# A change to a kernel

A Trainium2 kernel in raw Bass. Each change is traced through the code before it is run; then its result is given, and at the end why.

## The inputs

From the reference program:

~~~python
kernel_name = 'mk_prb_d1_jaxref_r4_3e92ba'
~~~

The reference program's inputs, by name, type and shape:

~~~text
L0_attn_u: float32 [16, 1024, 256]
L0_attn_in_proj_w: float32 [1156, 256]
L0_attn_conv_w: float32 [640, 4]
L0_attn_conv_b: float32 [640]
L0_attn_dt_bias: float32 [4]
L0_attn_A_log: float32 [4]
L0_attn_D: float32 [4]
L0_attn_x_norm_w: float32 [256]
L0_attn_x_norm_b: float32 [256]
L0_attn_rms_w: float32 [512]
L0_attn_out_proj_w: float32 [256, 512]
L0_ffn_w_gate: float32 [704, 256]
L0_ffn_w_up: float32 [704, 256]
L0_ffn_w_down: float32 [256, 704]
~~~

## The kernel

This version passes the check below. Parts that the changes do not touch are left out, as marked.

~~~python
from contextlib import ExitStack
import concourse.bass as bass
from concourse import mybir
F32 = mybir.dt.float32
F32R = mybir.dt.float32r
U32 = mybir.dt.uint32
ALU = mybir.AluOpType
ACT = mybir.ActivationFunctionType
AX = mybir.AxisListType
P = 128
TILES = 4
BLOCK = P * TILES
HALVES = 2
TAPS = 4
FP4 = 16
EPS = 1e-5
ROUND = 1.5 * 2.0 ** 22
EXPONENT = 0x7F800000
JUST_BELOW = 1.0 - 2.0 ** -24
SIXTH = 1.0 / 6.0
class Place:
    def __init__(self, seq, off):
        self.seq, self.off = seq, off
    def count(self, per, extra):
        return self.seq * (HALVES * per) + (self.off * per + extra)
    def plus(self, n):
        return Place(self.seq, self.off + n)
class Signal:
    def __init__(self, sem, per, unit=1):
        self.sem, self.per, self.unit = sem, per, unit
        self.credit = per * unit
    def at(self, place, n=None):
        n = self.per - 1 if n is None else n
        return self.sem, place.count(self.per * self.unit, (self.per + n + 1) * self.unit)
class Banks:
    def __init__(self, filled, setup, jobs):
        self.filled_sem = filled
        self.slot, self.per = {}, [0] * len(filled)
        self.order = [[name for name, b in jobs if b == bank] for bank in range(len(filled))]
        self.read_by = {}
        for name, bank in jobs:
# ... lines 42 to 44 left out
        self.before = list(self.per)
        self.setup = []
        for bank in setup:
# ... lines 48 to 51 left out
    def of(self, *name):
        return self.slot[name][0]
    def filled(self, place, *name):
        b, i = self.slot[name]
        return self.filled_sem[b], place.count(self.per[b], self.before[b] + i + 1)
    def emptied(self, place, *name):
        b, i = self.slot[name]
        signal, ahead, n = self.read_by[self.order[b][i - 1]]
        return signal.at(place.plus(ahead - (i == 0)), n)
    def setup_filled(self, n):
        b, i = self.setup[n]
        return self.filled_sem[b], i + 1
def build(nc, u, in_proj_w, conv_w, conv_b, dt_bias, A_log, D_skip, x_norm_w, x_norm_b, rms_w,
          out_proj_w, w_gate, w_up, w_down, out):
    SEQS, LEN, DIM = u.shape
    INNER = out_proj_w.shape[1]
    HEADS = A_log.shape[0]
    FF = w_gate.shape[0]
    CONV = conv_w.shape[0]
    STATE = (CONV - INNER) // 2
    KT = DIM // P
    ZT = INNER // P
    XT = CONV // P
    assert LEN == HALVES * BLOCK and INNER == HEADS * P and HEADS == ZT and 2 * STATE == P
    MT = ZT + XT + 1
    DT0 = INNER + CONV
    FT = -(-FF // P)
    FR = FF - (FT - 1) * P
    FH = FF // 2
    WB = DIM // FP4
    HB = FF // FP4
    u_rows = u.rearrange("s (f t p) d -> s f p t d", p=P, t=TILES)
    out_rows = out.rearrange("s (f t p) d -> s f p t d", p=P, t=TILES)
    with ExitStack() as ctx:
        def sb(name, shape, dt=F32):
            return ctx.enter_context(nc.sbuf_tensor(name, shape, dt))
        def sem(name):
            return ctx.enter_context(nc.semaphore(name))
# ... lines 90 to 97 left out
        after = sb("after", [P, P])
# ... lines 99 to 122 left out
        xn = xv[:, :].rearrange("p (t d) -> p t d", t=TILES)
# ... lines 124 to 127 left out
        xqt = [sb("xqt_hi", [P, KT, BLOCK], F32R), sb("xqt_lo", [P, KT, BLOCK], F32R)]
# ... lines 129 to 142 left out
        before = sb("before", [P, XT, TAPS - 1])
# ... lines 144 to 167 left out
        WBLOCKS = (2 * FT * DIM + 2 * FF) // FP4
        wamax, wrs = xdt_flat[:, 0:WBLOCKS], xdt_flat[:, WBLOCKS:2 * WBLOCKS]
        assert 2 * DIM + INNER <= 2 * HEADS * P and 2 * WBLOCKS <= 2 * HEADS * P
        banks = [ctx.enter_context(nc.psum_tensor(f"bank{b}", [P, 512], F32)) for b in range(8)]
        jobs, turns = [], [0, 1, 2, 3, 4, 5, 6, 7]
        def job(*name):
            jobs.append((name, turns[0]))
            turns.append(turns.pop(0))
        def ffn_jobs(t):
            for j in range(2):
                job("gate", t, j)
                job("up", t, j)
        job("dt")
        x_order = [XT - 1] + list(range(ZT))
# ... lines 182 to 186 left out
        ffn_jobs(0)
        for m in range(ZT):
            job("z", m)
        job("xtok", 0)
        job("score", 0)
        for t in range(TILES):
            if t < TILES - 1:
                ffn_jobs(t + 1)
            if t == TILES - 2:
                own = [turns.pop(0) for k in range(KT)]
                for k in range(KT):
                    jobs.append((("next", "u", k), own[k]))
            if t == TILES - 1:
                for k in range(KT):
                    jobs.append((("next", "q", k), own[k]))
            if t < TILES - 1:
                job("xtok", t + 1)
                job("score", t + 1)
            job("y", t)
            job("state", t)
            if t:
                job("sumsq", t - 1)
                job("out", t - 1)
            job("ht", t, 0)
            job("ht", t, 1)
        job("sumsq", TILES - 1)
        job("out", TILES - 1)
        a_in, a_out = 0, MT * DIM
        a_gate = a_out + 2 * INNER
        a_up = a_gate + FT * DIM
        a_down = a_up + FT * DIM
        a_end = a_down + 2 * FF
        raw_in = arena[:, a_in:a_out].rearrange("p (m d) -> p m d", m=MT)
        raw_out = arena[:, a_out:a_gate].rearrange("p (m d) -> p m d", m=2)
        raw_gate = arena[:, a_gate:a_up].rearrange("p (m d) -> p m d", m=FT)
        raw_up = arena[:, a_up:a_down].rearrange("p (m d) -> p m d", m=FT)
        raw_down = arena[:, a_down:a_end].rearrange("p (m d) -> p m d", m=2)
        raw_q = arena[:, a_gate:a_end]
        scratch = both[:, :]
        assert a_end <= 4 * part and max(a_end - a_gate, MT * DIM) <= (XT + ZT) * BLOCK
        moves = []
        for k in range(KT):
            for m0 in range(0, MT, 4):
                ms = range(m0, min(m0 + 4, MT))
                n = (min(m0 * P + 4 * P, DT0 + HEADS)) - m0 * P
                moves.append(([raw_in[:, m, k * P:(k + 1) * P] for m in ms], n, P,
                              (win_hi[:, k, m0 * P:m0 * P + n], win_lo[:, k, m0 * P:m0 * P + n])))
            for raw, c0 in ((raw_gate, 0), (raw_up, FF)):
                for m0 in range(0, FT, 4):
                    ms = range(m0, min(m0 + 4, FT))
                    n = min(m0 * P + 4 * P, FF) - m0 * P
                    moves.append(([raw[:, m, k * P:(k + 1) * P] for m in ms], n, P,
                                  (wgu_hi[:, k, c0 + m0 * P:c0 + m0 * P + n], wgu_lo[:, k, c0 + m0 * P:c0 + m0 * P + n])))
        for k0 in range(0, ZT, 2):
            moves.append(([raw_out[:, m, k * P:(k + 1) * P] for k in (k0, k0 + 1) for m in range(2)],
                          2 * DIM, P, (wout_t[:, k0:k0 + 2, :].rearrange("p k d -> p (k d)"),)))
        for k0 in range(0, FT, 1):
            w = P if k0 < FT - 1 else FR
            moves.append(([raw_down[:, m, k0 * P:k0 * P + w] for m in range(2)], DIM, w,
                          (wdown_t[0:w, k0, :],)))
        readers, reads = [], [0, 0]
        for n, (_, _, _, dst) in enumerate(moves):
            e = 0 if len(dst) == 2 else n % 2
            reads[e] += 1
            readers.append((e, reads[e]))
        bank = Banks([sem(f"bank{b}_filled") for b in range(8)],
                     [n % 8 for n in range(len(moves) + 1)], jobs)
        def signal(name, per, unit=1):
            return Signal(sem(name), per, unit)
# ... lines 256 to 283 left out
        xqt_done = signal("xqt_done", KT)
# ... lines 285 to 311 left out
        xqt_hi_done = signal("xqt_hi_done", KT)
# ... lines 313 to 330 left out
        xq_done = signal("xq_done", 1)
# ... lines 332 to 342 left out
        bank.read_by = {("dt",): (dtr_done, 0, 0)}
# ... lines 344 to 358 left out
        def blocks(eng, body):
            with eng.Fori(0, SEQS - 1) as seq:
                for half_ in range(HALVES):
                    body(Place(seq, half_), half_, True)
            for half_ in range(HALVES):
                body(Place(SEQS - 1, half_), half_, half_ < HALVES - 1)
        def tap_of(at, n, j):
            group = groups[n > groups[0][-1]]
            return tap_done.at(at, group[0] * (TAPS - 1) + len(group) * j + n - group[0])
# ... lines 368 to 370 left out
        def _(sp):
            for s in (loaded, stored, c_moved):
                sp.sem_inc(s.sem, s.credit)
            sp.dma_start(u_in[:, 0], u_rows[0, 0]).then_inc(loaded.sem, 16)
            sp.wait_ge(zeros_done, 1)
            sp.dma_start(raw_gate[:, 0:FT - 1], w_gate[0:(FT - 1) * P, :].rearrange("(m p) d -> p m d", p=P)).then_inc(weights_in, 16)
            sp.dma_start(raw_gate[0:FR, FT - 1], w_gate[(FT - 1) * P:FF, :]).then_inc(weights_in, 16)
            sp.dma_start(raw_up[:, 0:FT - 1], w_up[0:(FT - 1) * P, :].rearrange("(m p) d -> p m d", p=P)).then_inc(weights_in, 16)
            sp.dma_start(raw_up[0:FR, FT - 1], w_up[(FT - 1) * P:FF, :]).then_inc(weights_in, 16)
            sp.dma_start(raw_down, w_down.rearrange("(m p) d -> p m d", p=P)).then_inc(weights_in, 16)
            sp.dma_start(raw_in[:, 0:MT - 1], in_proj_w[0:DT0, :].rearrange("(m p) d -> p m d", p=P)).then_inc(weights_in, 16)
            sp.dma_start(raw_in[0:HEADS, MT - 1], in_proj_w[DT0:DT0 + HEADS, :]).then_inc(weights_in, 16)
            sp.dma_start(raw_out, out_proj_w.rearrange("(m p) d -> p m d", p=P)).then_inc(weights_in, 16)
            def body(at, h, more):
                if more:
                    nxt = at.plus(1)
                    sp.wait_ge(*stored.at(at.plus(-1)))
                    sp.sem_inc(waited, 1)
                    src = u_rows[at.seq, 1] if h == 0 else u_rows[at.seq + 1, 0]
                    sp.dma_start(u_in[:, (h + 1) % 2], src).then_inc(loaded.sem, 16)
                sp.wait_ge(*xc_done.at(at, 0))
                sp.sem_inc(waited, 1)
                sp.wait_ge(*ce_done.at(at.plus(-1)))
                sp.sem_inc(waited, 1)
                sp.wait_ge(*bank.filled(at.plus(-1), "score", TILES - 1))
                sp.dma_start(ct[:, :], xc[STATE:P, XT - 1, :]).then_inc(c_moved.sem, 16)
                sp.wait_ge(*out_done.at(at))
                sp.sem_inc(waited, 1)
                sp.dma_start(out_rows[at.seq, h], u_in[:, h]).then_inc(stored.sem, 16)
            blocks(sp, body)
            sp.wait_ge(*stored.at(Place(SEQS - 1, 1)))
        @blk.tensor
        def _(pe):
# ... lines 404 to 419 left out
            pe.wait_ge(moved[0], reads[0] + 1)
            def turn(at, name, source, ready):
                for k in range(KT):
                    pe.wait_ge(*ready.at(at))
                    pe.wait_ge(*bank.emptied(at.plus(-1), "next", name, k))
                    for t in range(TILES):
                        mm = nc.tensor.transpose(banks[bank.of("next", name, k)][:, t * P:(t + 1) * P],
                                                 source[:, t, k * P:(k + 1) * P], ident[:, :])
                    mm.then_inc(bank.filled_sem[bank.of("next", name, k)], 1)
            def thrice(w_hi, w_lo, x):
                return [(k, wt, part_) for k in range(KT) for wt, part_ in ((w_hi, x[0]), (w_lo, x[0]), (w_hi, x[1]))]
            def in_proj(at, name, col, m):
                b = bank.of(name, m)
                pe.wait_ge(*bank.emptied(at, name, m))
                for n, (k, wt, x) in enumerate(thrice(win_hi, win_lo, u2t)):
                    mm = nc.tensor.matmul(banks[b][:, :], wt[:, k, col:col + P], x[:, k, :],
                                          start=(n == 0), stop=(n == 3 * KT - 1))
                mm.then_inc(bank.filled_sem[b], 1)
            def ffn_up(at, t):
                for j in range(2):
                    for name, c0 in (("gate", j * FH), ("up", FF + j * FH)):
                        b = bank.of(name, t, j)
                        pe.wait_ge(*bank.emptied(at, name, t, j))
                        for n, (k, wt, x) in enumerate(thrice(wgu_hi, wgu_lo, xqt)):
                            mm = nc.tensor.matmul(banks[b][:, 0:FH], x[:, k, t * P:(t + 1) * P],
                                                  wt[:, k, c0:c0 + FH], start=(n == 0), stop=(n == 3 * KT - 1))
                        mm.then_inc(bank.filled_sem[b], 1)
            turn(start, "u", u2n, u2n_done)
            turn(start, "q", xn, xq_done)
            def body(at, h, more):
# ... lines 450 to 459 left out
                for t in range(TILES):
# ... lines 461 to 467 left out
                    nc.tensor.matmul(banks[b][0:STATE, :], ones[:, 0:STATE], rows, start=True, stop=True).then_inc(bank.filled_sem[b], 1)
                pe.wait_ge(*xqt_done.at(at))
                ffn_up(at, 0)
                for m in range(ZT):
                    in_proj(at, "z", m * P, m)
                def scan_in(t):
                    cols = slice(t * P, (t + 1) * P)
                    b = bank.of("xtok", t)
                    pe.wait_ge(*xc_done.at(at))
                    pe.wait_ge(*bank.emptied(at, "xtok", t))
                    for m in range(ZT):
                        mm = nc.tensor.transpose(banks[b][:, m * P:(m + 1) * P], xc[:, m, cols], ident[:, :])
                    mm.then_inc(bank.filled_sem[b], 1)
                    b = bank.of("score", t)
                    pe.wait_ge(*c_moved.at(at))
                    pe.wait_ge(*bank.emptied(at, "score", t))
                    nc.tensor.transpose(banks[b][:, 0:P], xc[:, XT - 1, cols], ident[:, :])
                    nc.tensor.matmul(banks[b][:, P:2 * P], xc[0:STATE, XT - 1, cols], ct[:, cols],
                                     start=True, stop=True).then_inc(bank.filled_sem[b], 1)
                def scan_out(t):
                    first = h == 0 and t == 0
                    b = bank.of("y", t)
                    pe.wait_ge(*xdt_done.at(at, t))
                    pe.wait_ge(*att_done.at(at, t))
                    if not first:
                        pe.wait_ge(*ce_done.at(at, t))
                        pe.wait_ge(*state_done.at(*((at, t - 1) if t else (at.plus(-1), TILES - 1))))
                    pe.wait_ge(*bank.emptied(at, "y", t))
                    for m in range(HEADS):
                        mm = nc.tensor.matmul(banks[b][:, m * P:(m + 1) * P], xdt[:, t % 2, m], att[:, t % 2, m],
                                              start=True, stop=first)
                        if not first:
                            mm = nc.tensor.matmul(banks[b][:, m * P:(m + 1) * P], state[:, t % 2, m], ce[:, t % 2, m],
                                                  start=False, stop=True)
                    mm.then_inc(bank.filled_sem[b], 1)
                    b = bank.of("state", t)
                    pe.wait_ge(*bw_done.at(at, t))
                    pe.wait_ge(*bank.emptied(at, "state", t))
                    for m in range(HEADS):
                        mm = nc.tensor.matmul(banks[b][0:STATE, m * P:(m + 1) * P], bw[:, t % 2, m], xdt[:, t % 2, m],
                                              start=True, stop=True)
                    mm.then_inc(bank.filled_sem[b], 1)
                def h_turn(t):
                    pe.wait_ge(*hq_done.at(at, t))
                    for part_, ks in ((0, range(0, 4)), (1, range(4, FT))):
                        b = bank.of("ht", t, part_)
                        pe.wait_ge(*bank.emptied(at, "ht", t, part_))
                        for q, k in enumerate(ks):
                            w = P if k < FT - 1 else FR
                            mm = nc.tensor.transpose(banks[b][0:w, q * P:(q + 1) * P],
                                                     hv[:, t % 2, k * P:k * P + w], ident[:, :])
                        mm.then_inc(bank.filled_sem[b], 1)
                def output(t):
                    b = bank.of("out", t)
                    pe.wait_ge(*ht_done.at(at, 2 * t + 1))
                    pe.wait_ge(*bank.emptied(at, "out", t))
                    for k in range(FT):
                        w = P if k < FT - 1 else FR
                        nc.tensor.matmul(banks[b][:, DIM:2 * DIM], ht[0:w, t % 2, k, :], wdown_t[0:w, k, :],
                                         start=(k == 0), stop=(k == FT - 1))
                    b = bank.of("sumsq", t)
                    pe.wait_ge(*gsum_done.at(at, t))
                    pe.wait_ge(*bank.emptied(at, "sumsq", t))
                    nc.tensor.matmul(banks[b][:, 0:1], gsq[:, t % 2, 0], ones[:, 0:1], start=True,
                                     stop=True).then_inc(bank.filled_sem[b], 1)
                    b = bank.of("out", t)
                    for m in range(ZT):
                        mm = nc.tensor.matmul(banks[b][:, 0:DIM], g[:, t % 2, m], wout_t[:, m, :],
                                              start=(m == 0), stop=(m == ZT - 1))
                    mm.then_inc(bank.filled_sem[b], 1)
                scan_in(0)
                for t in range(TILES):
                    if t < TILES - 1:
                        ffn_up(at, t + 1)
                    if t == TILES - 2 and more:
                        turn(at.plus(1), "u", u2n, u2n_done)
                    if t == TILES - 1 and more:
                        turn(at.plus(1), "q", xn, xq_done)
                    if t < TILES - 1:
                        scan_in(t + 1)
                    scan_out(t)
                    if t:
                        output(t - 1)
                    h_turn(t)
                output(TILES - 1)
            blocks(pe, body)
        @blk.scalar
        def _(act):
            for s in (xc_round, u2t_hi_done, xqt_hi_done, dte_done, dtl_done, halo_done, u2n_done, xraw_done, tap3_done, decay_done, carry_done, zs_done,
                      xc_done, xd_done, sg_done, hc_done, ht_done, gsq_done):
                act.sem_inc(s.sem, s.credit)
            for dst, src in ((xw_bc, x_norm_w), (xb_bc, x_norm_b), (rw_bc, rms_w), (d_bc[:, :], D_skip), (a_bc[:, :], A_log)):
                act.dma_start(dst, src.unsqueeze(0).broadcast_to((P, src.shape[0]))).then_inc(params_in, 16)
            act.dma_start(cw[:, :, :], conv_w.rearrange("(m p) j -> p m j", p=P)).then_inc(params_in, 16)
            act.dma_start(cb[:, :], conv_b.rearrange("(m p) -> p m", p=P),
                          allow_slow_non_contiguous=True).then_inc(params_in, 16)
            act.dma_start(dtb4[:, :], dt_bias.unsqueeze(1)).then_inc(params_in, 16)
            act.wait_ge(params_in, 8 * 16)
            act.activation(a_bc[:, :], a_bc[:, :], ACT.Exp).then_inc(a_exp, 1)
            for n, (srcs, width, rows, dst) in enumerate(moves):
                if len(dst) == 2 or readers[n][0] == 1:
                    act.wait_ge(*bank.setup_filled(n))
                    act.activation(dst[0], banks[bank.setup[n][0]][0:rows, 0:width],
                                   ACT.Copy).then_inc(weight_hi if len(dst) == 2 else moved[1], 1)
            def turned(at, name, dst, done, guard):
                for k in range(KT):
                    b = bank.of("next", name, k)
                    act.wait_ge(*bank.filled(at.plus(-1), "next", name, k))
                    if guard is not None:
                        act.wait_ge(*guard)
                    act.activation(dst[:, k, :], banks[b][:, :], ACT.Copy).then_inc(done.sem, 1)
            def x_round(at):
                act.wait_ge(*xe_done.at(at))
                act.activation(xe[:, :], xe[:, :], ACT.Relu, bias=round_bias[:, 0:1], scale=ROUND).then_inc(xc_round.sem, 1)
            def gates(at, t):
                for j in range(2):
                    b = bank.of("gate", t, j)
                    act.wait_ge(*bank.filled(at, "gate", t, j))
                    act.wait_ge(*(h_done.at(at, 2 * t - 2 + j) if t else h_done.at(at.plus(-1), 2 * TILES - 2 + j)))
                    act.activation(sg[:, j * FH:(j + 1) * FH], banks[b][:, 0:FH], ACT.Silu).then_inc(sg_done.sem, 1)
            def norm_again(at):
                act.wait_ge(*rstd2_done.at(at))
                act.wait_ge(*xn_done.at(at))
                for t in range(TILES):
                    ins = act.activation(u2n[:, t], xn[:, t], ACT.Copy, scale=rstd2[:, t:t + 1])
                ins.then_inc(u2n_done.sem, 1)
            act.wait_ge(consts_done, 4)
# ... lines 595 to 598 left out
            def h_round(at, t):
                act.wait_ge(*he_done.at(at, t))
                act.activation(he[:, t % 2], he[:, t % 2], ACT.Relu, bias=round_bias[:, 0:1], scale=ROUND).then_inc(hc_done.sem, 1)
            def body(at, h, more):
# ... lines 603 to 639 left out
                gates(at, 0)
                if more:
                    act.wait_ge(*bank.filled(at.plus(-1), "next", "u", KT - 1))
                    norm_again(at.plus(1))
                for m in range(ZT):
# ... lines 645 to 653 left out
                    act.activation(zs[:, m, :], banks[b][:, :], ACT.Silu, bias=bias[:, m:m + 1]).then_inc(zs_done.sem, 1)
                h_round(at, 0)
                def square(t):
                    act.wait_ge(*g_done.at(at, t))
                    if t < 2:
                        act.wait_ge(*bank.filled(at.plus(-1), "sumsq", TILES - 2 + t))
                    else:
                        act.wait_ge(*bank.filled(at, "sumsq", t - 2))
                    act.activation(gsq[:, t % 2], g[:, t % 2], ACT.Square).then_inc(gsq_done.sem, 1)
                for t in range(TILES):
                    if t < TILES - 1:
                        gates(at, t + 1)
                    if t == 0 and more:
                        x_round(at.plus(1))
                    if t == TILES - 2 and more:
                        turned(at.plus(1), "u", u2t[0], u2t_hi_done, bank.filled(at, "z", ZT - 1))
                    if t == TILES - 1 and more:
                        turned(at.plus(1), "q", xqt[0], xqt_hi_done, bank.filled(at, "up", TILES - 1, 1))
                    if t < TILES - 1:
                        h_round(at, t + 1)
                    square(t)
                    for part_, k0, k1, rows in ((0, 0, 4, P), (1, 4, FT - 1, P), (1, FT - 1, FT, FR)):
                        b = bank.of("ht", t, part_)
                        act.wait_ge(*bank.filled(at, "ht", t, part_))
                        if t < 2:
                            act.wait_ge(*bank.filled(at.plus(-1), "out", TILES - 2 + t))
                        else:
                            act.wait_ge(*bank.filled(at, "out", t - 2))
                        c0 = (k0 - 4 * part_) * P
                        ins = act.activation(ht[0:rows, t % 2, k0:k1].rearrange("p k i -> p (k i)"),
                                             banks[b][0:rows, c0:c0 + (k1 - k0) * P], ACT.Copy)
                        if k1 != FT - 1:
                            ins.then_inc(ht_done.sem, 1)
            blocks(act, body)
        @blk.gpsimd
        def _(pool):
            for s in (rstd1_done, rstd2_done, xv_done, xq_done, da_done, da_upto_done, att_done, ce_done,
                      kept_done, hq_done, hv_done, rg_done, g_done, gpair_done, gsum_done):
                pool.sem_inc(s.sem, s.credit)
            pool.memset(raw_in[:, MT - 1], 0.0)
            pool.memset(raw_gate[:, FT - 1], 0.0)
            pool.memset(raw_up[:, FT - 1], 0.0).then_inc(zeros_done, 1)
            pool.memset(minus_half[:, :], -0.5)
            pool.memset(half[:, :], 0.5)
            pool.memset(ident[:, :], 0.0)
            pool.memset(upto[:, :], 1.0)
# ... lines 700 to 711 left out
            def roots(at):
                pool.wait_ge(*mv_done.at(at))
                pool.tensor_tensor(rstd1[:, :], ve[:, :], minus_half[:, 0:TILES], ALU.pow).then_inc(rstd1_done.sem, 1)
                pool.wait_ge(*var2_done.at(at))
                pool.tensor_tensor(rstd2[:, :], ve2[:, :], minus_half[:, 0:TILES], ALU.pow).then_inc(rstd2_done.sem, 1)
            def spread(x, n):
                return x.unsqueeze(2).broadcast_to((P, n, FP4))
            def x_over_scale(at):
                pool.wait_ge(*xscale_done.at(at))
                pool.wait_ge(*u2n_done.at(at))
                pool.tensor_tensor(xv[:, :].rearrange("p (b e) -> p b e", e=FP4),
                                   xn.rearrange("p t (b e) -> p (t b) e", e=FP4),
                                   spread(xrs[:, :], TILES * WB), ALU.mult).then_inc(xv_done.sem, 1)
            def x_times_scale(at):
                pool.wait_ge(*xround_done.at(at))
                v = xv[:, :].rearrange("p (b e) -> p b e", e=FP4)
                pool.tensor_tensor(v, v, spread(xs[:, :], TILES * WB), ALU.mult).then_inc(xq_done.sem, 1)
            roots(start)
            pool.wait_ge(*xscale_done.at(start))
# ... lines 731 to 735 left out
            def h_over_scale(at, t):
                pool.wait_ge(*hscale_done.at(at, t))
                v = hv[:, t % 2].rearrange("p (b e) -> p b e", e=FP4)
                pool.tensor_tensor(v, v, spread(hrs[:, t % 2], HB), ALU.mult).then_inc(hv_done.sem, 1)
            def h_times_scale(at, t):
                pool.wait_ge(*hround_done.at(at, t))
                v = hv[:, t % 2].rearrange("p (b e) -> p b e", e=FP4)
                pool.tensor_tensor(v, v, spread(hs[:, t % 2], HB), ALU.mult).then_inc(hq_done.sem, 1)
            def rms_root(at, t):
                pool.wait_ge(*rq_done.at(at, t))
                pool.tensor_tensor(rg[:, t % 2:t % 2 + 1], rq[:, t % 2:t % 2 + 1], minus_half[:, 0:1],
                                   ALU.pow).then_inc(rg_done.sem, 1)
            def body(at, h, more):
# ... lines 749 to 752 left out
                for t in range(TILES):
                    if t == 0:
                        pool.wait_ge(*bank.filled(at.plus(-1), "cum", TILES - 1))
                    pool.tensor_tensor(da_upto[:, t], upto[:, :].unsqueeze(1).broadcast_to((P, HEADS, P)),
                                       da[:, t].unsqueeze(2).broadcast_to((P, HEADS, P)), ALU.mult).then_inc(da_upto_done.sem, 1)
                if more:
                    roots(at.plus(1))
                h_over_scale(at, 0)
                def gated(t):
                    pool.wait_ge(*yd_done.at(at, t))
                    pool.wait_ge(*zs_done.at(at))
                    pool.tensor_tensor(g[:, t % 2], g[:, t % 2], zs[:, :, t * P:(t + 1) * P], ALU.mult).then_inc(g_done.sem, 1)
                def add_squares(t):
                    pool.wait_ge(*gsq_done.at(at, t))
                    pool.tensor_tensor(gsq[:, t % 2, 0:2], gsq[:, t % 2, 0:2], gsq[:, t % 2, 2:4], ALU.add).then_inc(gpair_done.sem, 1)
                    pool.wait_ge(*gpair_done.at(at, t))
                    pool.tensor_tensor(gsq[:, t % 2, 0], gsq[:, t % 2, 0], gsq[:, t % 2, 1], ALU.add).then_inc(gsum_done.sem, 1)
                for t in range(TILES):
                    pool.wait_ge(*scm_done.at(at, t))
                    pool.wait_ge(*decay_done.at(at, t))
                    if t < 2:
                        pool.wait_ge(*bank.filled(at.plus(-1), "state", TILES - 2 + t))
                    else:
                        pool.wait_ge(*bank.filled(at, "state", t - 2))
                    pool.tensor_tensor(att[:, t % 2], decay[:, t], scm[:, t % 2].unsqueeze(1).broadcast_to((P, HEADS, P)),
                                       ALU.mult).then_inc(att_done.sem, 1)
                    pool.wait_ge(*carry_done.at(at, t))
                    pool.wait_ge(*c_moved.at(at))
                    pool.tensor_tensor(ce[:, t % 2], carry[:, t],
                                       ct[:, t * P:(t + 1) * P].unsqueeze(1).broadcast_to((STATE, HEADS, P)),
                                       ALU.mult).then_inc(ce_done.sem, 1)
                    if t == 0 and more:
                        x_over_scale(at.plus(1))
                    if t:
                        gated(t - 1)
                    if h or t:
                        pool.wait_ge(*state_done.at(*((at, t - 1) if t else (at.plus(-1), TILES - 1))))
                        pool.tensor_tensor(kept[:, :, :], state[:, t % 2],
                                           carry[:, t, :, P - 1:P].broadcast_to((STATE, HEADS, P)),
                                           ALU.mult).then_inc(kept_done.sem, 1)
                    else:
                        pool.sem_inc(kept_done.sem, 1)
                    if t > 1:
                        rms_root(at, t - 2)
                    h_times_scale(at, t)
                    if t < TILES - 1:
                        h_over_scale(at, t + 1)
                    if t:
                        add_squares(t - 1)
                    if t == 2 and more:
                        x_times_scale(at.plus(1))
                gated(TILES - 1)
                add_squares(TILES - 1)
                rms_root(at, TILES - 2)
                rms_root(at, TILES - 1)
            blocks(pool, body)
        @blk.vector
        def _(dve):
            for s in (stats_done, mv_done, var2_done, rstd12_done, xn_done, xamax_done, xs_done, xrs_done,
                      xscale_done, xe_done, xt_done, xround_done, dtr_done, minus_abs_done, one_plus_done, lost_done, dt_rest_done, dt_done, tap_done, u2t_done, xqt_done, h_done, hamax_done, hs_done, hrs_done,
                      hscale_done, he_done, htm_done, hround_done, xdt_done, scm_done, bw_done, rq_done, mix_done,
                      out_done, yd_done, state_done):
                dve.sem_inc(s.sem, s.credit)
            chain = [0]
            def link(ins):
                chain[0] += 1
                ins.then_inc(setup_dve, 1)
                dve.wait_ge(setup_dve, chain[0])
# ... lines 821 to 879 left out
            def norm_stats(at, h):
                dve.wait_ge(*loaded.at(at))
                for t in range(TILES):
                    dve.bn_stats(stats[:, t], u_in[:, h, t]).then_inc(stats_done.sem, 1)
                dve.wait_ge(*stats_done.at(at))
                dve.sem_inc(waited, 1)
                for t in range(TILES):
                    mm = dve.bn_aggr(mv[:, t], stats[:, t])
                mm.then_inc(rstd12_done.sem, 1)
                dve.wait_ge(*rstd12_done.at(at, 0))
                dve.tensor_scalar(ve[:, :], mv[:, :, 1], EPS, None, ALU.add).then_inc(mv_done.sem, 1)
            def norm_second(at):
                dve.wait_ge(*rstd1_done.at(at))
                dve.tensor_tensor(ve2[:, :], mv[:, :, 1], rstd1[:, :], ALU.mult).then_inc(xt_done.sem, 1)
                dve.wait_ge(*xt_done.at(at, 0))
                dve.tensor_tensor(ve2[:, :], ve2[:, :], rstd1[:, :], ALU.mult).then_inc(xt_done.sem, 1)
                dve.wait_ge(*xt_done.at(at, 1))
                dve.tensor_scalar(ve2[:, :], ve2[:, :], EPS, None, ALU.add).then_inc(var2_done.sem, 1)
            def norm_apply(at, h):
                for t in range(TILES):
                    ins = dve.tensor_scalar(xn[:, t], u_in[:, h, t], mv[:, t, 0:1], rstd1[:, t:t + 1], ALU.subtract, ALU.mult)
                ins.then_inc(xn_done.sem, 1)
            def x_scales(at):
                dve.wait_ge(*xn_done.at(at))
                dve.tensor_reduce(xs[:, :], xn.rearrange("p t (b e) -> p (t b) e", e=FP4), AX.X, ALU.max,
                                  apply_absolute_value=True).then_inc(xamax_done.sem, 1)
                dve.wait_ge(*xamax_done.at(at))
                dve.tensor_scalar(xs[:, :], xs[:, :], SIXTH, 1e-12, ALU.mult, ALU.max).then_inc(xs_done.sem, 1)
                dve.wait_ge(*xs_done.at(at))
                dve.reciprocal(xrs[:, :], xs[:, :]).then_inc(xrs_done.sem, 1)
                dve.wait_ge(*xrs_done.at(at))
                dve.tensor_scalar(xrs[:, :], xrs[:, :], JUST_BELOW, None, ALU.mult).then_inc(xscale_done.sem, 1)
            def x_exponent(at):
                dve.wait_ge(*xv_done.at(at))
                dve.tensor_scalar(xe[:, :].bitcast(U32), xv[:, :].bitcast(U32), EXPONENT, None,
                                  ALU.bitwise_and).then_inc(xe_done.sem, 1)
            def x_to_grid(at):
                dve.wait_ge(*xc_round.at(at))
                dve.scalar_tensor_tensor(out=xv[:, :], in0=xe[:, :], scalar=ROUND, in1=xv[:, :], op0=ALU.add,
                                         op1=ALU.add).then_inc(xt_done.sem, 1)
                dve.wait_ge(*xt_done.at(at, 2))
                dve.scalar_tensor_tensor(out=xv[:, :], in0=xe[:, :], scalar=ROUND, in1=xv[:, :], op0=ALU.add,
                                         op1=ALU.subtract, reverse1=True).then_inc(xround_done.sem, 1)
# ... lines 923 to 927 left out
            x_to_grid(start)
            def rest(at, name, dst, hi_done, done, guard):
                for k in range(KT):
                    if guard is not None:
                        dve.wait_ge(*guard)
                    dve.wait_ge(*hi_done.at(at, k))
                    dve.tensor_tensor(dst[1][:, k], banks[bank.of("next", name, k)][:, :], dst[0][:, k].bitcast(F32),
                                      ALU.subtract).then_inc(done.sem, 1)
            rest(start, "u", u2t, u2t_hi_done, u2t_done, None)
            rest(start, "q", xqt, xqt_hi_done, xqt_done, None)
            def h_make(at, t):
                for j in range(2):
                    b = bank.of("up", t, j)
                    dve.wait_ge(*bank.filled(at, "up", t, j))
                    dve.wait_ge(*sg_done.at(at, 2 * t + j))
                    if j == 0:
                        if t < 2:
                            dve.wait_ge(*bank.filled(at.plus(-1), "ht", TILES - 2 + t, 1))
                        else:
                            dve.wait_ge(*bank.filled(at, "ht", t - 2, 1))
                    dve.tensor_tensor(hv[:, t % 2, j * FH:(j + 1) * FH], sg[:, j * FH:(j + 1) * FH], banks[b][:, 0:FH],
                                      ALU.mult).then_inc(h_done.sem, 1)
                dve.wait_ge(*h_done.at(at, 2 * t + 1))
                dve.tensor_reduce(hs[:, t % 2], hv[:, t % 2].rearrange("p (b e) -> p b e", e=FP4), AX.X, ALU.max,
                                  apply_absolute_value=True).then_inc(hamax_done.sem, 1)
                dve.wait_ge(*hamax_done.at(at, t))
                dve.tensor_scalar(hs[:, t % 2], hs[:, t % 2], SIXTH, 1e-12, ALU.mult, ALU.max).then_inc(hs_done.sem, 1)
                dve.wait_ge(*hs_done.at(at, t))
                dve.reciprocal(hrs[:, t % 2], hs[:, t % 2]).then_inc(hrs_done.sem, 1)
                dve.wait_ge(*hrs_done.at(at, t))
                dve.tensor_scalar(hrs[:, t % 2], hrs[:, t % 2], JUST_BELOW, None, ALU.mult).then_inc(hscale_done.sem, 1)
            def h_exponent(at, t):
                dve.wait_ge(*hv_done.at(at, t))
                dve.tensor_scalar(he[:, t % 2].bitcast(U32), hv[:, t % 2].bitcast(U32), EXPONENT, None,
                                  ALU.bitwise_and).then_inc(he_done.sem, 1)
            def h_to_grid(at, t):
                dve.wait_ge(*hc_done.at(at, t))
                dve.scalar_tensor_tensor(out=hv[:, t % 2], in0=he[:, t % 2], scalar=ROUND, in1=hv[:, t % 2], op0=ALU.add,
                                         op1=ALU.add).then_inc(htm_done.sem, 1)
                dve.wait_ge(*htm_done.at(at, t))
                dve.scalar_tensor_tensor(out=hv[:, t % 2], in0=he[:, t % 2], scalar=ROUND, in1=hv[:, t % 2], op0=ALU.add,
                                         op1=ALU.subtract, reverse1=True).then_inc(hround_done.sem, 1)
            def body(at, h, more):
# ... lines 971 to 986 left out
                for group in groups:
                    for j in range(TAPS - 1):
                        for n in group:
# ... lines 990 to 997 left out
                            dve.scalar_tensor_tensor(out=xc[:, m, :], in0=xraw[:, m, j:j + BLOCK], scalar=cw[:, m, j:j + 1],
                                                     in1=xc[:, m, :], op0=ALU.mult, op1=ALU.add).then_inc(tap_done.sem, 1)
                        if group[0] == 0 and j == 0:
                            dve.wait_ge(*dt_rest_done.at(at))
                            dve.wait_ge(*dtl_done.at(at))
                            dve.wait_ge(*da_done.at(at.plus(-1)))
                            dve.tensor_tensor(dts[:, :, :].rearrange("p t h -> p (t h)"), dtr[:, :], dtl[:, :],
                                              ALU.add).then_inc(dt_done.sem, 1)
                if more:
                    norm_stats(nxt, (h + 1) % 2)
                    norm_second(nxt)
                    dve.wait_ge(*bank.filled(at.plus(-1), "next", "q", KT - 1))
                    norm_apply(nxt, (h + 1) % 2)
                h_make(at, 0)
                if more:
                    x_scales(nxt)
                def scan_operands(t):
                    b = bank.of("xtok", t)
                    dve.wait_ge(*bank.filled(at, "xtok", t))
                    if t < 2:
                        dve.wait_ge(*bank.filled(at.plus(-1), "state", TILES - 2 + t))
                    else:
                        dve.wait_ge(*bank.filled(at, "state", t - 2))
                    dve.tensor_tensor(xdt[:, t % 2], banks[b][:, :].rearrange("p (h i) -> p h i", h=HEADS),
                                      dts[:, t].unsqueeze(2).broadcast_to((P, HEADS, P)), ALU.mult).then_inc(xdt_done.sem, 1)
                    b2 = bank.of("score", t)
                    dve.wait_ge(*bank.filled(at, "score", t))
                    dve.tensor_tensor(scm[:, t % 2], banks[b2][:, P:2 * P], upto[:, :], ALU.mult).then_inc(scm_done.sem, 1)
                    dve.wait_ge(*decay_done.at(at, t))
                    dve.tensor_tensor(bw[:, t % 2], banks[b2][:, 0:STATE].unsqueeze(1).broadcast_to((P, HEADS, STATE)),
                                      decay[:, t, :, P - 1:P].broadcast_to((P, HEADS, STATE)), ALU.mult).then_inc(bw_done.sem, 1)
                scan_operands(0)
                h_exponent(at, 0)
                h_to_grid(at, 0)
                if more:
                    x_exponent(nxt)
                for t in range(TILES):
                    if t < TILES - 1:
                        h_make(at, t + 1)
                    if t == TILES - 2 and more:
                        rest(nxt, "u", u2t, u2t_hi_done, u2t_done, bank.filled(at, "z", ZT - 1))
                    if t < TILES - 1:
                        scan_operands(t + 1)
                    b = bank.of("y", t)
                    dve.wait_ge(*bank.filled(at, "y", t))
                    dve.wait_ge(*xd_done.at(at))
                    if t < 2:
                        dve.wait_ge(*bank.filled(at.plus(-1), "out", TILES - 2 + t))
                        dve.wait_ge(*gsq_done.at(at.plus(-1), TILES - 2 + t))
                    else:
                        dve.wait_ge(*bank.filled(at, "out", t - 2))
                        dve.wait_ge(*gsq_done.at(at, t - 2))
                    dve.tensor_tensor(g[:, t % 2], banks[b][:, :].rearrange("p (h i) -> p h i", h=HEADS),
                                      xd[:, :, t * P:(t + 1) * P], ALU.add).then_inc(yd_done.sem, 1)
                    b = bank.of("state", t)
                    dve.wait_ge(*bank.filled(at, "state", t))
                    psum = banks[b][0:STATE, :].rearrange("p (h i) -> p h i", h=HEADS)
                    dve.wait_ge(*kept_done.at(at, t))
                    if h == 0 and t == 0:
                        dve.tensor_copy(state[:, (t + 1) % 2], psum).then_inc(state_done.sem, 1)
                    else:
                        dve.tensor_tensor(state[:, (t + 1) % 2], psum, kept[:, :, :], ALU.add).then_inc(state_done.sem, 1)
                    if t < TILES - 1:
                        h_exponent(at, t + 1)
                    if t == TILES - 1 and more:
                        rest(nxt, "q", xqt, xqt_hi_done, xqt_done, bank.filled(at, "up", TILES - 1, 1))
                    if t:
                        self_rms(dve, at, t - 1)
                        output(at, h, t - 1)
                    if t < TILES - 1:
                        h_to_grid(at, t + 1)
                    if t == 1 and more:
                        x_to_grid(nxt)
                self_rms(dve, at, TILES - 1)
                output(at, h, TILES - 1)
            def self_rms(dve, at, t):
                b = bank.of("sumsq", t)
                dve.wait_ge(*bank.filled(at, "sumsq", t))
                dve.tensor_scalar(rq[:, t % 2:t % 2 + 1], banks[b][:, 0:1], 1.0 / INNER, EPS, ALU.mult,
                                  ALU.add).then_inc(rq_done.sem, 1)
            def output(at, h, t):
                b = bank.of("out", t)
                dve.wait_ge(*bank.filled(at, "out", t))
                dve.wait_ge(*rg_done.at(at, t))
                dve.scalar_tensor_tensor(out=u_in[:, h, t], in0=banks[b][:, 0:DIM], scalar=rg[:, t % 2:t % 2 + 1],
                                         in1=u_in[:, h, t], op0=ALU.mult, op1=ALU.add).then_inc(mix_done.sem, 1)
                dve.wait_ge(*mix_done.at(at, t))
                dve.tensor_tensor(u_in[:, h, t], u_in[:, h, t], banks[b][:, DIM:2 * DIM], ALU.add).then_inc(out_done.sem, 1)
            blocks(dve, body)
_INS = ["u", "in_proj_w", "conv_w", "conv_b", "dt_bias", "A_log", "D", "x_norm_w", "x_norm_b", "rms_w", "out_proj_w"]
_NAMES = ["L0_attn_" + n for n in _INS] + ["L0_ffn_w_gate", "L0_ffn_w_up", "L0_ffn_w_down"]
def kernel(**inputs):
# ... lines 1090 to 1095 left out
    for name in _NAMES:
        a = _np.ascontiguousarray(inputs[name])
        arrays[f"in_{name}"] = a
        args.append(nc.dram_tensor(f"in_{name}", a.shape, _mybir.dt.from_np(a.dtype), kind="ExternalInput").ap())
    shape = inputs["L0_attn_u"].shape
    args.append(nc.dram_tensor("out_0", shape, _mybir.dt.from_np(_np.dtype("float32")), kind="ExternalOutput").ap())
# ... lines 1102 to 1105 left out
~~~

## The check

Each version is built for the chip and then run in the instruction-level simulator with its race detector on. The run must end, and the outputs must be finite and agree with the reference within bounds. A version can fail by a data race, a semaphore race, a deadlock, NaN or inf, wrong values, a read of memory that it has not written, or a refusal by the build. The simulator fills memory that was never written with NaN and refuses most reads of bytes that still belong to an earlier tile.

## Change 1, to the kernel above

~~~diff
--- before.py
+++ after.py
@@ -196,9 +196,6 @@
                 own = [turns.pop(0) for k in range(KT)]
                 for k in range(KT):
                     jobs.append((("next", "u", k), own[k]))
-            if t == TILES - 1:
-                for k in range(KT):
-                    jobs.append((("next", "q", k), own[k]))
             if t < TILES - 1:
                 job("xtok", t + 1)
                 job("score", t + 1)
@@ -209,6 +206,8 @@
                 job("out", t - 1)
             job("ht", t, 0)
             job("ht", t, 1)
+        for k in range(KT):
+            jobs.append((("next", "q", k), own[k]))
         job("sumsq", TILES - 1)
         job("out", TILES - 1)
         a_in, a_out = 0, MT * DIM
@@ -541,14 +540,14 @@
                         ffn_up(at, t + 1)
                     if t == TILES - 2 and more:
                         turn(at.plus(1), "u", u2n, u2n_done)
-                    if t == TILES - 1 and more:
-                        turn(at.plus(1), "q", xn, xq_done)
                     if t < TILES - 1:
                         scan_in(t + 1)
                     scan_out(t)
                     if t:
                         output(t - 1)
                     h_turn(t)
+                if more:
+                    turn(at.plus(1), "q", xn, xq_done)
                 output(TILES - 1)
             blocks(pe, body)
         @blk.scalar
@@ -663,15 +662,14 @@
                 for t in range(TILES):
                     if t < TILES - 1:
                         gates(at, t + 1)
-                    if t == 0 and more:
-                        x_round(at.plus(1))
+                    if t:
+                        square(t - 1)
                     if t == TILES - 2 and more:
                         turned(at.plus(1), "u", u2t[0], u2t_hi_done, bank.filled(at, "z", ZT - 1))
-                    if t == TILES - 1 and more:
-                        turned(at.plus(1), "q", xqt[0], xqt_hi_done, bank.filled(at, "up", TILES - 1, 1))
+                    if t == 2 and more:
+                        x_round(at.plus(1))
                     if t < TILES - 1:
                         h_round(at, t + 1)
-                    square(t)
                     for part_, k0, k1, rows in ((0, 0, 4, P), (1, 4, FT - 1, P), (1, FT - 1, FT, FR)):
                         b = bank.of("ht", t, part_)
                         act.wait_ge(*bank.filled(at, "ht", t, part_))
@@ -684,6 +682,9 @@
                                              banks[b][0:rows, c0:c0 + (k1 - k0) * P], ACT.Copy)
                         if k1 != FT - 1:
                             ins.then_inc(ht_done.sem, 1)
+                if more:
+                    turned(at.plus(1), "q", xqt[0], xqt_hi_done, bank.filled(at, "up", TILES - 1, 1))
+                square(TILES - 1)
             blocks(act, body)
         @blk.gpsimd
         def _(pool):
@@ -776,15 +777,13 @@
                         pool.wait_ge(*bank.filled(at, "state", t - 2))
                     pool.tensor_tensor(att[:, t % 2], decay[:, t], scm[:, t % 2].unsqueeze(1).broadcast_to((P, HEADS, P)),
                                        ALU.mult).then_inc(att_done.sem, 1)
+                    if t:
+                        gated(t - 1)
                     pool.wait_ge(*carry_done.at(at, t))
                     pool.wait_ge(*c_moved.at(at))
                     pool.tensor_tensor(ce[:, t % 2], carry[:, t],
                                        ct[:, t * P:(t + 1) * P].unsqueeze(1).broadcast_to((STATE, HEADS, P)),
                                        ALU.mult).then_inc(ce_done.sem, 1)
-                    if t == 0 and more:
-                        x_over_scale(at.plus(1))
-                    if t:
-                        gated(t - 1)
                     if h or t:
                         pool.wait_ge(*state_done.at(*((at, t - 1) if t else (at.plus(-1), TILES - 1))))
                         pool.tensor_tensor(kept[:, :, :], state[:, t % 2],
@@ -792,18 +791,20 @@
                                            ALU.mult).then_inc(kept_done.sem, 1)
                     else:
                         pool.sem_inc(kept_done.sem, 1)
+                    if t:
+                        add_squares(t - 1)
+                    h_times_scale(at, t)
                     if t > 1:
                         rms_root(at, t - 2)
-                    h_times_scale(at, t)
                     if t < TILES - 1:
                         h_over_scale(at, t + 1)
-                    if t:
-                        add_squares(t - 1)
-                    if t == 2 and more:
+                    if t == 1 and more:
+                        x_over_scale(at.plus(1))
+                    if t == 3 and more:
                         x_times_scale(at.plus(1))
                 gated(TILES - 1)
+                rms_root(at, TILES - 2)
                 add_squares(TILES - 1)
-                rms_root(at, TILES - 2)
                 rms_root(at, TILES - 1)
             blocks(pool, body)
         @blk.vector
@@ -1029,8 +1030,6 @@
                 scan_operands(0)
                 h_exponent(at, 0)
                 h_to_grid(at, 0)
-                if more:
-                    x_exponent(nxt)
                 for t in range(TILES):
                     if t < TILES - 1:
                         h_make(at, t + 1)
@@ -1038,6 +1037,10 @@
                         rest(nxt, "u", u2t, u2t_hi_done, u2t_done, bank.filled(at, "z", ZT - 1))
                     if t < TILES - 1:
                         scan_operands(t + 1)
+                    if t == 2 and more:
+                        x_exponent(nxt)
+                    if t > 1:
+                        output(at, h, t - 2)
                     b = bank.of("y", t)
                     dve.wait_ge(*bank.filled(at, "y", t))
                     dve.wait_ge(*xd_done.at(at))
@@ -1059,15 +1062,14 @@
                         dve.tensor_tensor(state[:, (t + 1) % 2], psum, kept[:, :, :], ALU.add).then_inc(state_done.sem, 1)
                     if t < TILES - 1:
                         h_exponent(at, t + 1)
-                    if t == TILES - 1 and more:
-                        rest(nxt, "q", xqt, xqt_hi_done, xqt_done, bank.filled(at, "up", TILES - 1, 1))
+                        h_to_grid(at, t + 1)
+                    if t == 2 and more:
+                        x_to_grid(nxt)
                     if t:
                         self_rms(dve, at, t - 1)
-                        output(at, h, t - 1)
-                    if t < TILES - 1:
-                        h_to_grid(at, t + 1)
-                    if t == 1 and more:
-                        x_to_grid(nxt)
+                output(at, h, TILES - 2)
+                if more:
+                    rest(nxt, "q", xqt, xqt_hi_done, xqt_done, bank.filled(at, "up", TILES - 1, 1))
                 self_rms(dve, at, TILES - 1)
                 output(at, h, TILES - 1)
             def self_rms(dve, at, t):
~~~

### Trace

1. The diff, hunk by hunk.
 - Job list: the `("next", "q", k)` entries move from the start of t=3 to after its `ht` jobs. This touches `own` banks and slot indices.
 - PE: `turn(..., "q", ...)` moves after the t loop, before `output(TILES - 1)`.
 - ACT, loop head: `square(t)` becomes `square(t - 1)` placed earlier; `x_round` moves from t=0 to t=2; `turned` for "q" leaves the loop.
 - ACT, loop tail: `turned` "q" and `square(3)` come after the loop. Touches `xqt`, `gsq`.
 - Pool: `gated(t - 1)` goes ahead of `ce`; `add_squares` goes ahead of `h_times_scale`; `x_over_scale` moves to t=1 and `x_times_scale` to t=3; the tail is reordered.
 - DVE: `x_exponent` moves from before the loop to t=2; `output(t - 2)` is placed at t=2,3 after `scan_operands`; `h_to_grid` follows `h_exponent`; `x_to_grid` moves to t=2; `rest` "q" and `output(2)` come after the loop.

2. Sizes. `raw_out` is viewed with `m=2` over the rows of `out_proj_w`, and its moves put four P-wide blocks into width `2 * DIM`, so DIM=256 and KT=2. `xtok` rows and `y` fill 512 columns split by `h=HEADS`; a bank holds 512 fp32, so HEADS is 4.

3. Does moving the "q" jobs change any bank's order? `own = [turns.pop(0) for k in range(KT)]` removes two banks at t=2 and never returns them, and the "next" entries do not advance `turns`. No later `job` call can land in those banks. Their order still ends in next-u, next-q, with the same index i and the same `per`. `filled` and `emptied` values for every job stay equal. This question closes on that `pop`.

4. Which banks are these? Name the bank of the first ffn_jobs(0) entry r (lines 182 to 186 are left out, but they only set r). Counting modulo 8:
 - ffn 0: r to r+3; z: r+4 to r+7; xtok0 r, score0 r+1.
 - t=0: ffn 1 r+2 to r+5; xtok1 r+6, score1 r+7, y0 r, state0 r+1, ht0 r+2, r+3.
 - t=1: ffn 2 r+4 to r+7; xtok2 r, score2 r+1, y1 r+2, state1 r+3, sumsq0 r+4, out0 r+5, ht1 r+6, r+7.
 - t=2: ffn 3 r to r+3; then own = [r+4, r+5].
 So in bank r+4 the job before next-u k=0 is sumsq0, and in bank r+5 the job before next-u k=1 is out0. This holds in both versions.

5. What does PE wait on at `turn(at.plus(1), "u", u2n, u2n_done)`, t=2? `pe.wait_ge(*bank.emptied(at.plus(-1), "next", name, k))` with the argument at+1 refers to this block. It takes `self.order[b][i - 1]`, thus for k=1 the reader of out0. The `read_by` table is partly left out. The printed reader of the `out` bank is DVE's `output`, whose second instruction reads `banks[b][:, DIM:2 * DIM]` and increments `out_done`; any signal that guards this bank must come from that function or later. For k=0 it is the reader of sumsq0, `self_rms(dve, at, 0)`.

6. Where do these stand in DVE's new order? By hand, block 0, `more` true:
 - t=0: h_make(1), scan_operands(1), y0, state0, h_exponent(1), h_to_grid(1).
 - t=1: h_make(2), scan_operands(2), y1, state1, h_exponent(2), h_to_grid(2), self_rms(0).
 - t=2: h_make(3), rest "u", scan_operands(3), x_exponent, output(0), y2, ...
 sumsq0 is read at t=1, so k=0 of the turn can proceed. output(0) now stands after rest "u". Before the change, `output(at, h, t - 1)` ran at t=1, ahead of it.

7. Does rest "u" need what output(0) releases? `dve.wait_ge(*hi_done.at(at, k))` with `u2t_hi_done`, KT=2, waits for the second increment of the next block when k=1. Its only source for that block is ACT's `turned`, which waits `bank.filled(at.plus(-1), "next", name, k)` for k=1. That fill is the increment on PE's last transpose of k=1, which sits behind the wait of step 5 for output(0). The chain is: DVE rest "u" k=1, then ACT turned k=1, then PE turn k=1, then DVE output(0), which comes later in DVE's own program. A wait on DVE blocks the instructions behind it; the Trainium skill gives the VectorE queue as strict FIFO. The cycle closes.

8. Could credits let one of these waits pass? `u2t_hi_done.at(place, k)` gives `place.count(per, per + k + 1)`; for block 1, k=1 that is 2 + 2 + 2 = 6. ACT starts with a credit of 2, adds 2 for `start` and only reaches 6 after both next-block copies. For PE, taking `out_done` with per=4, the value for block 0, t=0 is 4 + 0 + 1 = 5 against a credit of 4, so the first output is really required. The same would hold of `mix_done`, which is also in `output`. No credit covers it.

9. The other early steps, to see whether anything stops sooner.
 - DVE h_to_grid(1) at t=0 needs ACT h_round(1), which needs h_exponent(1), just before it on DVE. ACT reaches it after gates(1), which needs ffn 1 and sg released by h_make(0). This closes.
 - At t=1 Pool's `gated(0)` needs y0, and zs, both earlier. ACT `square(0)` at t=1 needs g0, which Pool produces after att1; att1 needs scm1 and decay1, both earlier. This closes.
 - PE output(0) at t=1 needs gsum0 (Pool t=1, after kept1, which needs state0) and ht0 from ACT at t=0. This closes, so self_rms(0) is reached.
 - ACT at t=1 passes h_round(2): DVE supplies h_exponent(2) after state1, and Pool supplied h_over_scale(2) after h_times_scale(1). This closes.
 - Pool `x_over_scale` at t=1 needs `xscale_done` from x_scales and u2n, both set before the loop.

10. Later places. `x_exponent` stands before ACT's x_round only via `xe_done`, and ACT's t=2 order puts turned "u" ahead of x_round, so neither is reached. `rest` "q" after output(2) would need `xq_done`; Pool's x_times_scale at t=3 needs DVE's x_to_grid at t=2, also beyond the stall. The g, gsq and rq waits moved with their functions, so no guard was dropped: `dve.wait_ge(*bank.filled(...,"out", t - 2))` and `square`'s sumsq waits are still printed. Each semaphore touched keeps its single incrementing engine.

11. Weighing. The cycle of step 7 is met in the very first block at t=2, on every schedule, because each of its four edges is a queue order or a wait that only the blocked party can meet. The left-out `read_by` line could change the name of the signal but not that output(0) is the reader of bank r+5. The forecast is a hang: DVE in `rest` "u" k=1, ACT in `turned`, PE in `turn` k=1.

Verdict before the run: it deadlocks (chance of passing: 3 in 100).

### Result

The version deadlocked.

~~~text
DeadlockException: Deadlock detected!
simulate(): machine quiescent with 14 timeline(s) still parked — deadlock:
  Core 0: DVE waits for ACT, ACT waits for PE, PE waits for DVE.
  The program has branches, so an instruction said to be still to come may never run.
  Core 0: DVE is stuck at I-4180 (TensorTensor, kernel.py:935): u2t_hi_done (Sem162) is 5 and must be >= 6. ACT I-2512 (Activation, kernel.py:577) adds 1 on each pass of its loop, and ACT is stuck in that loop at I-2514; 5 more instructions would add to it.
  Core 0: ACT is stuck at I-2514 (EventSemaphore, just before kernel.py:577): bank3_filled (Sem103) is 19 and must be >= 20. PE I-338 (Matmult, kernel.py:434) adds 1 on each pass of its loop, and PE is stuck in that loop at I-667; 29 more instructions would add to it.
  Core 0: PE is stuck at I-667 (Matmult, kernel.py:425): out_done (Sem158) is 4 and must be >= 5. DVE I-4194 (TensorTensor, kernel.py:1087) would add 1, but comes 8 instructions after I-4180, where DVE 
~~~

## Trying a fix

Step 7 found this cycle. DVE's u2t_hi_done 5 of 6 is `rest` "u" at k=1, ACT's bank3_filled 19 of 20 is its source, and PE's out_done 4 of 5 needs output(0), which must precede `rest`.

~~~diff
--- before.py
+++ after.py
@@ -1034,4 +1034,6 @@
                     if t < TILES - 1:
                         h_make(at, t + 1)
+                    if t > 1:
+                        output(at, h, t - 2)
                     if t == TILES - 2 and more:
                         rest(nxt, "u", u2t, u2t_hi_done, u2t_done, bank.filled(at, "z", ZT - 1))
@@ -1040,6 +1042,4 @@
                     if t == 2 and more:
                         x_exponent(nxt)
-                    if t > 1:
-                        output(at, h, t - 2)
                     b = bank.of("y", t)
                     dve.wait_ge(*bank.filled(at, "y", t))
~~~

With output(0) first, PE can finish the turn. Its rg_done comes from Pool's rms_root(0) at t=2, behind add_squares(1) and h_times_scale(2); these need ACT's square(1), before `turned`, and DVE's work of t=1, so no new cycle appears. Counts and guards stay. The risk is a second fault, hidden in the late "q" turn or in left-out lines; the printed waits there close. Chance of passing: 86 in 100.

The patched version passed the check.

The pass confirms the cause, and the check found no second fault behind the first. The patched version was not run on a chip. The patch cures the fault: `output(0)` now runs before DVE waits for the turned "u". Given up is only its place at t=2 behind `rest` "u", `scan_operands(3)` and `x_exponent`. At t=3 nothing stood between, so that order is unchanged, and the rest of the change stays.

## Why change 1 failed

The deciding rule comes from the code: each engine keeps its program order, and a wait holds back all that stands behind it, so an increment that another engine waits for must not stand behind a wait that needs, directly or through further engines, something behind that engine's wait. Before the change, `output(at, h, t - 1)` ran `output(0)` at t=1, ahead of `rest` at t=2, and this kept the ring open.

A chip should hang too (not run): the Trainium skill, in its hang-debugging page, names unsatisfiable semaphore waits as a cause, and its TensorE page calls the VectorE queue strict FIFO.

The trace in hindsight. The forecast and its cause were right. Steps 4 to 7 decided it, and they hold. Recounted, r+5 being bank 3 in the message makes r equal to 6. Step 8's 6 for `u2t_hi_done` and 5 against 4 for `out_done` match the message.

Step 5 could only infer the guard, since the `read_by` table is mostly left out, and step 8 took per=4 for `out_done` without its declaration. The message bears out both. The trace named no second fault, and the patched version showed none.

To carry over. When a reader of a PSUM bank is moved later on its engine, find the bank's next filler from the job order, and check that no wait now ahead of the reader depends, directly or through other engines, on that fill or on anything behind it on the engine that makes it.
